# A change to a kernel

A Trainium2 kernel in raw Bass. Each change is traced through the code before it is run; then its result is given, and at the end why.

## The inputs

From the reference program:

~~~python
kernel_name = 'mk_recurrent_d1_jaxref_r4_7b965c'
~~~

The reference program's inputs, by name, type and shape:

~~~text
L0_attn_x: float32 [4, 1024, 256]
L0_attn_time_mix_k: float32 [256]
L0_attn_time_mix_v: float32 [256]
L0_attn_time_mix_r: float32 [256]
L0_attn_time_decay: float32 [256]
L0_attn_time_first: float32 [256]
L0_attn_Wk: float32 [256, 256]
L0_attn_Wv: float32 [256, 256]
L0_attn_Wr: float32 [256, 256]
L0_attn_Wo: float32 [256, 256]
L0_attn_ln_w: float32 [256]
L0_attn_ln_b: float32 [256]
L0_ffn_router_weight: float32 [8, 256]
L0_ffn_correction_bias: float32 [8]
L0_ffn_w_gate: float32 [8, 256, 128]
L0_ffn_w_up: float32 [8, 256, 128]
L0_ffn_w_down: float32 [8, 128, 256]
L0_ffn_sw_gate: float32 [256, 128]
L0_ffn_sw_up: float32 [256, 128]
L0_ffn_sw_down: float32 [128, 256]
~~~

## The kernel

This version passes the check below. Parts that the changes do not touch are left out, as marked.

~~~python
from contextlib import ExitStack
import concourse.bass as bass
from concourse import mybir
F32 = mybir.dt.float32
F32R = mybir.dt.float32r
BF16 = mybir.dt.bfloat16
I32 = mybir.dt.int32
U32 = mybir.dt.uint32
ALU = mybir.AluOpType
ACT = mybir.ActivationFunctionType
AX = mybir.AxisListType
ds = bass.ds
P = 128
BATCH, SEQ, C = 4, 1024, 256
TOKENS = BATCH * SEQ
KC = C // P
EXPERTS, INNER, TOPK = 8, 128, 2
TILES = TOKENS // P
GROUP = 512
GT = GROUP // P
GROUPS = TOKENS // GROUP
ROW = C + 2
SORTED_TILES = TOKENS * TOPK // P + EXPERTS
SORTED_ROWS = SORTED_TILES * P
EW = 2 * KC * INNER + C
SHARED = EXPERTS
LN_EPS = 1e-5
OUT_OF_RANGE = float(TOKENS * TOPK)
REMOVED = -1e30
XRING, YRING = 8, 8
# ... lines 31 to 43 left out
def gated_time_mix_kernel(nc, x, vectors, bias, router, wk_wo, wr_wv, expert_w, out):
    sorted_rows = nc.dram_tensor("sorted_rows", [SORTED_ROWS, ROW], F32).ap()
    expert_rows = nc.dram_tensor("expert_rows", [TOKENS * TOPK, C], F32).ap()
    x_tiles = x.rearrange("b (j p) c -> p (b j) c", p=P)
    out_tiles = out.rearrange("b (j p) c -> p (b j) c", p=P)
    expert_tiles = expert_rows.rearrange("(j p k) c -> p j (k c)", p=P, k=TOPK)
    with ExitStack() as ctx:
        def sb(name, shape, dt=F32):
            return ctx.enter_context(nc.sbuf_tensor(name, shape, dt))
        def sem(name):
            return ctx.enter_context(nc.semaphore(name))
        rows = sb("rows", [P, TILES, ROW])
        shared_out = sb("shared_out", [P, TILES * C])
        wx_hi = sb("wx_hi", [P, EXPERTS + 1, EW], F32R)
        wx_lo = sb("wx_lo", [P, EXPERTS + 1, EW], F32R)
# ... lines 59 to 66 stand in the diff
        mid_lo = sb("mid_lo", [P, 2, GROUP], F32R)
        xring = sb("xring", [P, XRING, ROW])
        pad_row = sb("pad_row", [P, ROW])
        dest = sb("dest", [P, XRING], U32)
        vec = sb("vec", [P, 7, KC])
        mk, mv, mr, v_decay, v_first, ln_w, ln_b = range(7)
        bias_sb = sb("bias_sb", [P, EXPERTS])
        router_f = sb("router_f", [P, KC, EXPERTS])
        decay = sb("decay", [P, KC])
        first = sb("first", [P, KC])
        stats = sb("stats", [P, TILES, 6])
        mean = sb("mean", [P, TILES])
        var = sb("var", [P, TILES])
        rstd = sb("rstd", [P, TILES])
        rstd2 = sb("rstd2", [P, TILES])
        tmp_a = sb("tmp_a", [P, TILES])
        tmp_b = sb("tmp_b", [P, TILES])
        ident = sb("ident", [P, P])
        before = sb("before", [P, P], BF16)
# ... lines 86 to 88 left out
        weight1 = sb("weight1", [P, TILES])
        weight2 = sb("weight2", [P, TILES])
# ... lines 91 to 95 left out
        scratch = sb("scratch", [P, 8196])
# ... lines 97 to 99 left out
        stage = scratch[:, 0:9 * EW].rearrange("p (e w) -> p e w", e=9)
        silu_g = scratch[:, 9 * EW:9 * EW + GROUP]
        h_shared = scratch[:, 9 * EW + GROUP:9 * EW + 2 * GROUP]
        GK = KC * GROUP
        z = scratch[:, 0:GK].rearrange("p (t c) -> p t c", t=GT)
        xt = [scratch[:, GK + h * KC * (GROUP + 1):GK + (h + 1) * KC * (GROUP + 1)].rearrange(
            "p (k t) -> p k t", k=KC) for h in range(2)]
        at = GK + 2 * KC * (GROUP + 1)
        diff = [scratch[:, at:at + GK], sb("diff_odd", [P, GK])[:]]
        mix_k = scratch[:, at + GK:at + 2 * GK]
        rwkv = scratch[:, at + 2 * GK:at + 3 * GK]
        y_new = scratch[:, at + 3 * GK:at + 4 * GK]
        r_gate = scratch[:, at + 4 * GK:at + 5 * GK]
# ... lines 113 to 126 stand in the diff
        rows_kept = sem("rows_kept")
        vec_in, router_in, shared_in = sem("vec_in"), sem("router_in"), sem("shared_in")
        attn_in, experts_in, wa_in = sem("attn_in"), sem("experts_in"), sem("wa_in")
        pads_out = sem("pads_out")
# ... lines 131 to 138 stand in the diff
        shared_w_set, params_set = sem("shared_w_set"), sem("params_set")
        dve_step = sem("dve_step")
        var_eps, root_set, norm_set = sem("var_eps"), sem("root_set"), sem("norm_set")
        rstd2_set = sem("rstd2_set")
        xn_set, t_done, thi_set, tlo_set = sem("xn_set"), sem("t_done"), sem("thi_set"), sem("tlo_set")
# ... lines 144 to 149 stand in the diff
        mix_k_set, mix_r_set, mix_v_set = sem("mix_k_set"), sem("mix_r_set"), sem("mix_v_set")
        k_hi_set, k_lo_set, k_done = sem("k_hi_set"), sem("k_lo_set"), sem("k_done")
        r_done, r_set, v_done = sem("r_done"), sem("r_set"), sem("v_done")
        scan_set, k_read, v_read, rwkv_set = sem("scan_set"), sem("k_read"), sem("v_read"), sem("rwkv_set")
        rwhi_set, rwlo_set, y_done = sem("rwhi_set"), sem("rwlo_set"), sem("y_done")
        last_set = sem("last_set")
        y_copied, s_set = sem("y_copied"), sem("s_set")
        e_t_done, e_hi_set, e_lo_set, e_gu_done = sem("e_t_done"), sem("e_hi_set"), sem("e_lo_set"), sem("e_gu_done")
        e_silu_set, e_h_set, e_ht_done = sem("e_silu_set"), sem("e_h_set"), sem("e_ht_done")
        e_hhi_set, e_hlo_set, e_down_done = sem("e_hhi_set"), sem("e_hlo_set"), sem("e_down_done")
        e_y_set = [sem("e_y_even_set"), sem("e_y_odd_set")]
        dest_set, scatter_ready = sem("dest_set"), sem("scatter_ready")
        part_set, routed_set, sum_set, silu_y_set = sem("part_set"), sem("routed_set"), sem("sum_set"), sem("silu_y_set")
        gated_set, out_set = sem("gated_set"), sem("out_set")
        block = ctx.enter_context(nc.Block())
        def f32(ap):
            return ap.bitcast(F32)
        @block.sync
        def _(sp):
# ... lines 169 to 179 left out
            sp.dma_start(sorted_rows.rearrange("(i p) c -> p i c", p=P),
                         pad_row[:].unsqueeze(1).to_broadcast([P, SORTED_TILES, ROW])).then_inc(pads_out, 16)
            for g in range(GROUPS):
                sp.wait_ge(scattered[g], 16 * TOPK * GT)
            sp.wait_ge(r_done, 2 * GROUPS)
            sp.wait_ge(v_done, 2 * GROUPS)
            def load_sorted(i, slot, reused):
                if reused:
                    sp.wait_ge(e_t_done, i - XRING + 1)
                    sp.wait_ge(dest_set, i - XRING + 1)
# ... lines 190 to 220 stand in the diff
            nc.gpsimd.memset(pad_row[:, C:C + 1], OUT_OF_RANGE).then_inc(pad_set, 1)
            nc.gpsimd.memset(pad_row[:, C + 1:C + 2], -1.0).then_inc(pad_set, 1)
            nc.gpsimd.memset(ident[:], 0.0).then_inc(const_set, 1)
            nc.gpsimd.memset(ones[:], 1.0).then_inc(const_set, 1)
# ... lines 225 to 239 left out
            def difference(g):
                b = g % 2
                pool.wait_ge(xt_set, 2 * g + 2)
                if g >= 2:
                    pool.wait_ge(mix_v_set, 2 * g - 2)
                if b == 1:
                    nc.gpsimd.tensor_copy(xt[1][:, :, 0:1], xt[0][:, :, GROUP:GROUP + 1]).then_inc(edge_set, 1)
                    pool.wait_ge(edge_set, g // 2 + 1)
                nc.gpsimd.tensor_tensor(diff[b].rearrange("p (k t) -> p k t", k=KC), xt[b][:, :, 1:GROUP + 1],
                                        xt[b][:, :, 0:GROUP], ALU.subtract).then_inc(diff_set, 1)
            def add_y(g):
                pool.wait_ge(scattered[g], 16 * TOPK * GT)
                pool.wait_ge(y_copied, 2 * g + 2)
                row = rows[:, g * GT:(g + 1) * GT, 0:C]
                nc.gpsimd.tensor_tensor(row, y_new.rearrange("p (t c) -> p t c", t=GT), row,
                                        ALU.add).then_inc(s_set, 1)
            pool.wait_ge(edge_zero, 1)
            difference(0)
            difference(1)
            pool.wait_ge(pads_out, 16)
# ... lines 260 to 275 stand in the diff
                pool.sem_inc(scatter_ready, 1)
                nc.gpsimd.indirect_dma_start(
                    expert_rows, bass.IndirectOffsetOnAxis(ap=dest[:, r:r + 1], axis=0),
                    yring[:, r % YRING, :], None, bounds_check=last_row,
                    oob_is_err=False).then_inc(yring_out[r % YRING], 16)
            last_row = pool.to_reg(TOKENS * TOPK - 1)
# ... lines 282 to 296 stand in the diff
            def shared_group(g, b, first_, last_):
                if not last_:
                    if not first_:
                        act.wait_ge(logit_done, g)
                        act.wait_ge(up_done, g)
                    t_hi(g + 1, 1 - b)
                act.wait_ge(xn_set, g * GT + GT)
                nc.scalar.copy(rows[:, ds(g * GT, GT), 0:C], x_norm[:, b * GT:(b + 1) * GT, :]).then_inc(rows_kept, 1)
# ... lines 305 to 307 left out
                nc.scalar.activation(silu_g, bank[:, 2, :], ACT.Silu).then_inc(silu_set, 1)
                if first_:
                    act.wait_ge(experts_in, 32)
                nc.scalar.copy(wx_hi[:, ds(g, 1)], stage[:, ds(g, 1)]).then_inc(experts_hi_set, 1)
                act.wait_ge(h_set, g + 1)
                nc.scalar.copy(mid_hi[:, b, :], h_shared).then_inc(hhi_set, 1)
                if not first_:
                    shared_store(g - 1)
            def shared_store(g):
                act.wait_ge(down_done, g + 1)
# ... lines 318 to 323 stand in the diff
            with act.Fori(0, (GROUPS - 2) // 2) as k:
# ... lines 325 to 337 stand in the diff
            def set_xt(g, b):
                act.wait_ge(zt_done, g + 1)
                for k in range(KC):
                    nc.scalar.activation(xt[b][:, k, 1:GROUP + 1], bank[:, k, :], ACT.Identity,
                                         bias=vec[:, ln_b, k:k + 1], scale=vec[:, ln_w, k:k + 1]).then_inc(xt_set, 1)
            def k_hi(g):
                act.wait_ge(mix_k_set, 2 * g + 2)
                nc.scalar.copy(in_hi[:, 0, :], mix_k).then_inc(k_hi_set, 1)
# ... lines 346 to 359 left out
            def mix_group(g, b, before_=True, before2=True, after1=True, after2=True):
# ... lines 361 to 372 left out
                if after1:
                    act.wait_ge(k_done, g + 1)
                    k_hi(g + 1)
                if before_:
# ... lines 377 to 382 stand in the diff
            set_z(1)
            act.wait_ge(logit_done, GROUPS)
            k_hi(0)
# ... lines 386 to 395 left out
            def step(s, u, half, peeled=False):
# ... lines 397 to 403 left out
                if has(1):
# ... lines 405 to 407 left out
                    nc.scalar.activation(silu_t[:, (u - 1) % 2, :], bank[:, 2 + (u - 1) % 2, 0:INNER],
                                         ACT.Silu).then_inc(e_silu_set, 1)
                if has(2):
                    act.wait_ge(e_ht_done, s - 1)
                    if has(4):
                        act.wait_ge(e_down_done, s - 3)
                    nc.scalar.copy(mid_hi[:, u % 2, 0:INNER], bank[:, 4 + u % 2, 0:INNER]).then_inc(e_hhi_set, 1)
                if has(3) and (u - 3) % 2 == 0:
                    act.wait_ge(e_down_done, s - 2)
                    if has(3 + YRING):
                        act.wait_ge(yring_out[(u - 3) % YRING], 2 * (s - 3 - (u - 3) % YRING))
# ... lines 419 to 434 stand in the diff
            scores, choice, best = et(1), et(2), et(3)
            half = EXPERTS // 2
            dve.wait_ge(score_set, 1)
            dve.wait_ge(vec_in, 32)
            link(nc.vector.tensor_tensor(choice, scores, bias_sb[:].unsqueeze(2).to_broadcast([P, EXPERTS, TILES]), ALU.add))
# ... lines 440 to 462 left out
            small = route_tmp[7].rearrange("p (x t) -> p x t", x=8)
            is_one, tmp = (et(8), et(9)), et(10)
            for n in range(TOPK):
                top = small[:, 0]
                link(nc.vector.tensor_reduce(top, best.rearrange("p e t -> p t e"), AX.X, ALU.max))
                link(nc.vector.tensor_tensor(tmp, best, top.unsqueeze(1).to_broadcast([P, EXPERTS, TILES]), ALU.is_equal))
                link(nc.vector.tensor_tensor(tmp, tmp, prefer, ALU.mult))
                link(nc.vector.tensor_reduce(top, tmp.rearrange("p e t -> p t e"), AX.X, ALU.max))
                link(nc.vector.tensor_tensor(is_one[n], tmp, top.unsqueeze(1).to_broadcast([P, EXPERTS, TILES]), ALU.is_equal))
                if n == 0:
# ... lines 473 to 486 stand in the diff
            dve.wait_ge(counted, 1)
            within, total = bank[:, 7, 0:ET], bank[:, 7, ET:2 * ET]
            link(nc.vector.tensor_tensor_scan(route_tmp[13], route_tmp[12], total, 0.0, ALU.mult, ALU.add))
            cnt = small[:, 5, 0:EXPERTS]
            tiles = small[:, 6, 0:EXPERTS]
            ends = small[:, 6, EXPERTS:2 * EXPERTS]
# ... lines 493 to 504 left out
            link(nc.vector.tensor_tensor(place, place, starts.unsqueeze(2).to_broadcast([P, EXPERTS, TILES]), ALU.add))
            for n, to in enumerate((place1, place2)):
                link(nc.vector.tensor_tensor(tmp, is_one[n], place, ALU.mult))
                link(nc.vector.tensor_reduce(small[:, 1 + n], tmp.rearrange("p e t -> p t e"), AX.X, ALU.add))
# ... lines 509 to 517 stand in the diff
                link(nc.vector.tensor_scalar(weight_at[:, lo:lo + n], small[:, 7, 0:n], float(EXPERTS - 1), float(EW),
                                             ALU.min, ALU.mult))
            dve.sem_inc(places_set, 1)
        @block.vector
        def _(dve):
            steps = [0]
            def link(ins):
                steps[0] += 1
# ... lines 526 to 538 stand in the diff
            link(nc.vector.tensor_tensor(tmp_a[:], stats[:, :, 1], stats[:, :, 4], ALU.subtract))
            link(nc.vector.tensor_tensor(tmp_a[:], tmp_a[:], tmp_a[:], ALU.mult))
            link(nc.vector.tensor_scalar(tmp_a[:], tmp_a[:], 0.25, None, ALU.mult))
            link(nc.vector.tensor_tensor(tmp_b[:], stats[:, :, 2], stats[:, :, 5], ALU.add))
            link(nc.vector.scalar_tensor_tensor(var[:], tmp_b[:], 1.0 / C, tmp_a[:], ALU.mult, ALU.add))
            def inverse_root(to, n):
                dve.wait_ge(root_set, n)
                link(nc.vector.reciprocal(to[:], tmp_b[:]))
                link(nc.vector.tensor_tensor(tmp_b[:], to[:], to[:], ALU.mult))
                link(nc.vector.tensor_tensor(tmp_b[:], tmp_b[:], tmp_a[:], ALU.mult))
                link(nc.vector.tensor_scalar(tmp_b[:], tmp_b[:], -0.5, 1.5, ALU.mult, ALU.add))
# ... lines 550 to 558 stand in the diff
                    dve.wait_ge(rows_kept, g - 1)
                for t in tiles:
                    nc.vector.tensor_scalar(x_norm[:, b * GT + t, :], rows[:, g * GT + t, 0:C],
                                            mean[:, ds(g * GT + t, 1)], rstd[:, ds(g * GT + t, 1)],
                                            ALU.subtract, ALU.mult).then_inc(xn_set, 1)
            def t_lo(g, b):
                dve.wait_ge(thi_set, g + 1)
                nc.vector.tensor_tensor(in_lo[:, b, :], bank[:, 0:2, :].rearrange("p a c -> p (a c)"),
                                        f32(in_hi[:, b, :]), ALU.subtract).then_inc(tlo_set, 1)
            def shared_group(g, b, first_, last_, xn_ahead=True):
# ... lines 569 to 579 left out
                nc.vector.tensor_tensor(h_shared, bank[:, 3, :], silu_g, ALU.mult).then_inc(h_set, 1)
                if xn_ahead:
                    set_xn(g + 2, b, range(GT // 2, GT))
                dve.wait_ge(hhi_set, g + 1)
                if not first_:
                    dve.wait_ge(down_done, g)
# ... lines 586 to 604 stand in the diff
                shared_group(2 * k + 2, 0, False, False)
# ... lines 606 to 615 stand in the diff
                    nc.vector.scalar_tensor_tensor(to[:, cols], diff[b][:, cols], vec[:, which, k:k + 1],
                                                   xt[b][:, k, 0:GROUP], ALU.mult, ALU.add).then_inc(done, 1)
            def k_lo(g):
# ... lines 619 to 624 stand in the diff
                    dve.wait_ge(v_done, 2 * g + k + 1)
                    cols = slice(k * GROUP, (k + 1) * GROUP)
                    nc.vector.tensor_tensor(rwkv[:, cols], rwkv[:, cols], bank[:, 4 + k, :],
                                            ALU.mult).then_inc(v_read, 1)
                for k in range(KC):
# ... lines 630 to 632 left out
                    nc.vector.tensor_tensor(rwkv[:, cols], rwkv[:, cols], r_gate[:, cols],
                                            ALU.mult).then_inc(rwkv_set, 1)
# ... lines 635 to 638 left out
            def scan(g, b, before_):
# ... lines 640 to 650 left out
                for k in range(KC):
                    cols = slice(k * GROUP, (k + 1) * GROUP)
                    nc.vector.scalar_tensor_tensor(rwkv[:, cols], rwkv[:, cols], first[:, k:k + 1],
                                                   bank[:, 2 + k, :], ALU.mult, ALU.add).then_inc(k_read, 1)
            def mix_group(g, b, before_=True, after1=True):
# ... lines 656 to 658 left out
                mixture(mix_v, mix_v_set, mv, g, b)
                if after1:
                    dve.wait_ge(diff_set, g + 2)
                    mixture(mix_k, mix_k_set, mk, g + 1, 1 - b)
# ... lines 663 to 672 stand in the diff
                mix_group(2 * k + 2, 0)
            mix_group(GROUPS - 1, 1, after1=False)
            finish_rwkv(GROUPS - 1)
            def step(s, u, half, peeled=False):
                def has(d):
                    return not peeled or 0 <= s - d < SORTED_TILES
                if has(0):
                    dve.wait_ge(e_hi_set, s + 1)
                    nc.vector.tensor_tensor(in_lo[:, u % 2, 0:C], bank[:, u % 2, 0:C], f32(in_hi[:, u % 2, 0:C]),
                                            ALU.subtract).then_inc(e_lo_set, 1)
# ... lines 683 to 688 left out
                if has(2):
                    dve.wait_ge(e_hhi_set, s - 1)
                    nc.vector.tensor_tensor(mid_lo[:, u % 2, 0:INNER], bank[:, 4 + u % 2, 0:INNER],
                                            f32(mid_hi[:, u % 2, 0:INNER]), ALU.subtract).then_inc(e_hlo_set, 1)
                if has(3):
# ... lines 694 to 697 left out
                    nc.vector.scalar_tensor_tensor(dest[:, slot:slot + 1], xring[:, slot, C + 1:C + 2],
                                                   my_place[:, ds(s - 3, 1)], xring[:, slot, C:C + 1],
                                                   ALU.is_equal, ALU.add).then_inc(dest_set, 1)
                if has(3) and (u - 3) % 2 == 1:
# ... lines 702 to 725 stand in the diff
            def product(out_ap, hi_l, lo_l, hi_r, lo_r, first_, last_, lolo=False):
                nc.tensor.matmul(out_ap, hi_l, hi_r, start=first_, stop=False)
                nc.tensor.matmul(out_ap, hi_l, lo_r, start=False, stop=False)
                if lolo:
                    nc.tensor.matmul(out_ap, lo_l, lo_r, start=False, stop=False)
                return nc.tensor.matmul(out_ap, lo_l, hi_r, start=False, stop=last_)
            def transposes(g, b):
                pe.wait_ge(xn_set, GT * (g + 1))
                for k in range(KC):
                    for t in range(GT):
                        mm = nc.tensor.transpose(bank[:, k, t * P:(t + 1) * P],
                                                 x_norm[:, b * GT + t, k * P:(k + 1) * P], ident[:])
                mm.then_inc(t_done, 1)
            def gate_up(g, b):
                pe.wait_ge(thi_set, g + 1)
                pe.wait_ge(tlo_set, g + 1)
                for n, done in ((0, gate_done), (1, up_done)):
                    for k in range(KC):
                        cols = slice((2 * k + n) * INNER, (2 * k + n + 1) * INNER)
                        tok = slice(k * GROUP, (k + 1) * GROUP)
                        mm = product(bank[:, 2 + n, :], wx_hi[:, SHARED, cols], wx_lo[:, SHARED, cols],
                                     in_hi[:, b, tok], in_lo[:, b, tok], k == 0, k == KC - 1)
                    mm.then_inc(done, 1)
            def down(g, b):
# ... lines 750 to 752 left out
                for t in range(GT):
                    tok = slice(t * P, (t + 1) * P)
                    mm = product(bank[:, 5 + t // 2, (t % 2) * C:(t % 2 + 1) * C],
                                 mid_hi[:, b, tok], mid_lo[:, b, tok],
                                 wx_hi[:, SHARED, EW - C:EW], wx_lo[:, SHARED, EW - C:EW], True, True)
                mm.then_inc(down_done, 1)
            def logits(g, b, first_):
                if not first_:
                    pe.wait_ge(logit_read, g)
# ... lines 762 to 769 stand in the diff
                    pe.wait_ge(thi_set, g + 1)
                    pe.wait_ge(tlo_set, g + 1)
                    transposes(g + 1, 1 - b)
                if not first_:
                    pe.wait_ge(silu_set, g)
                    pe.wait_ge(h_set, g)
# ... lines 776 to 780 left out
            pe.wait_ge(shared_w_set, 2)
            shared_group(0, 0, True, False)
            with pe.Fori(0, (GROUPS - 2) // 2) as k:
                shared_group(2 * k + 1, 1, False, False)
# ... lines 785 to 800 stand in the diff
                    tok = slice(k * GROUP, (k + 1) * GROUP)
                    mm = product(bank[:, 2 + d, :], wa_hi[:, 0, k, cols], wa_lo[:, 0, k, cols],
                                 in_hi[:, 0, tok], in_lo[:, 0, tok], k == 0, k == KC - 1)
                return mm
            def project(w, d, bank_no, mixed):
                for k in range(KC):
                    mm = nc.tensor.matmul(bank[:, bank_no, :], wa[:, w, k, d * P:(d + 1) * P],
                                          mixed[:, k * GROUP:(k + 1) * GROUP], start=k == 0, stop=k == KC - 1)
                return mm
            def y_out(g, pair):
                for t in range(2):
                    for k in range(KC):
                        tok = slice((2 * pair + t) * P, (2 * pair + t + 1) * P)
                        mm = product(bank[:, 7 if pair == 0 else 0, t * C:(t + 1) * C],
# ... lines 815 to 817 left out
            def mix_group(g, b, before_=True, before2=True, after1=True):
# ... lines 819 to 827 left out
                for d in range(KC):
                    mm = project_k(d)
                mm.then_inc(k_done, 1)
                for d in range(KC):
# ... lines 832 to 834 left out
                    project(0, d, 6, mix_r).then_inc(r_done, 1)
# ... lines 836 to 841 left out
                        y_out(g - 1, d)
                pe.wait_ge(mix_v_set, 2 * g + 2)
                if before_:
# ... lines 845 to 851 stand in the diff
            pe.wait_ge(down_free, GROUPS + 1)
            mix_group(0, 0, before_=False, before2=False)
            mix_group(1, 1, before2=False)
            with pe.Fori(0, (GROUPS - 4) // 2) as k:
# ... lines 856 to 876 left out
            def step(s, u, half, peeled=False):
                def has(d):
                    return not peeled or 0 <= s - d < SORTED_TILES
                if has(0):
# ... lines 881 to 884 left out
                    for k in range(KC):
                        mm = nc.tensor.transpose(bank[:, u % 2, k * P:(k + 1) * P],
                                                 xring[:, slot, k * P:(k + 1) * P], ident[:])
                    mm.then_inc(e_t_done, 1)
                if has(1):
# ... lines 890 to 894 left out
                    for k in range(KC):
                        tok = slice(k * P, (k + 1) * P)
                        mm = product(bank[:, 2 + b, 0:2 * INNER], in_hi[:, b, tok], in_lo[:, b, tok],
# ... lines 898 to 942 left out
~~~

## The check

Each version is built for the chip and then run in the instruction-level simulator with its race detector on. The run must end, and the outputs must be finite and agree with the reference within bounds. A version can fail by a data race, a semaphore race, a deadlock, NaN or inf, wrong values, a read of memory that it has not written, or a refusal by the build. The simulator fills memory that was never written with NaN and refuses most reads of bytes that still belong to an earlier tile. The race detector takes semaphore waits and drains, with what follows from them, as order. Queue order serves between TensorE's matmuls and transposes, except in the row-tile case below; on another engine it does not order a compute instruction's write after an earlier compute instruction's read, whatever the distance. It also counts as data races, when nothing orders them, two engines on one PSUM bank and 32-partition quadrant, reads included; two matmuls from different row tiles of one tiling mode into one bank and quadrant; and two Pool instructions in which different Q7 cores both read or both write the same 16 partitions, the cores being counted from each operand's start partition. A wait on an engine's compute instruction covers its earlier compute instructions. Most reads of SBUF or PSUM bytes last written under another tensor's name are refused, padding included.

## Change 1, to the kernel above

~~~diff
--- before.py
+++ after.py
@@ -59,8 +59,7 @@
         wa_hi = sb("wa_hi", [P, 2, KC, C], F32R)
         wa_lo = sb("wa_lo", [P, 2, KC, C], F32R)
         wa = sb("wa", [P, 2, KC, C])
-        wr_hi = sb("wr_hi", [P, KC, EXPERTS], F32R)
-        wr_lo = sb("wr_lo", [P, KC, EXPERTS], F32R)
+        wr = sb("wr", [P, KC, 2, EXPERTS], F32R)
         in_hi = sb("in_hi", [P, 2, KC * GROUP], F32R)
         in_lo = sb("in_lo", [P, 2, KC * GROUP], F32R)
         mid_hi = sb("mid_hi", [P, 2, GROUP], F32R)
@@ -113,14 +112,23 @@
         xring_flat = xring[:].rearrange("p r c -> p (r c)")
         mix_r, mix_v = xring_flat[:, 0:GK], xring_flat[:, GK:2 * GK]
         ET = EXPERTS * TILES
-        route_tmp = [scratch[:, at + GK + n * ET:at + GK + (n + 1) * ET] for n in range(15)]
+        extra = sb("extra", [P, 2, ET])
+        rwkv_parts, y_parts, v_parts = [[a[:, n * ET:(n + 1) * ET] for n in range(4)] for a in (rwkv, y_new, mix_v)]
+        route_tmp = {1: y_parts[0], 8: y_parts[1], 9: y_parts[2], 7: y_parts[3],
+                     2: rwkv_parts[0], 3: rwkv_parts[1], 4: rwkv_parts[2], 5: rwkv_parts[3],
+                     6: v_parts[0], 11: v_parts[1], 12: v_parts[2], 13: v_parts[3],
+                     10: extra[:, 0], 14: extra[:, 1]}
         logit = scratch[:, 9 * EW + 2 * GROUP:9 * EW + 2 * GROUP + ET]
+        logit_low = extra[:, 0, 0:GT * EXPERTS].rearrange("p (e t) -> p e t", e=EXPERTS)
         silu_t = scratch[:, 7172:7172 + 2 * INNER].rearrange("p (b i) -> p b i", b=2)
         h_t = scratch[:, 7172 + 2 * INNER:7172 + 4 * INNER].rearrange("p (b i) -> p b i", b=2)
         yring = scratch[:, 0:YRING * C].rearrange("p (r c) -> p r c", r=YRING)
-        y_pair = scratch[:, 0:4 * GK].rearrange("p (b t c) -> p b t c", b=2, t=GT)
-        x_again = scratch[:, 4 * GK:6 * GK].rearrange("p (b t c) -> p b t c", b=2, t=GT)
-        acc = scratch[:, 6 * GK:7 * GK].rearrange("p (t c) -> p t c", t=GT)
+        x_again = scratch[:, YRING * C:YRING * C + 6 * GK].rearrange("p (g t c) -> p g t c", g=6, t=GT)
+        x_again_last = scratch[:, 0:2 * GK].rearrange("p (g t c) -> p g t c", g=2, t=GT)
+        X_EARLY = 5
+        y_slots = [w[:].rearrange("p e w -> p (e w)").bitcast(F32)[:, 0:6 * GK].rearrange(
+            "p (n t c) -> p n t c", n=3, t=GT) for w in (wx_hi, wx_lo)]
+        acc = [xring_flat[:, b * GK:(b + 1) * GK].rearrange("p (t c) -> p t c", t=GT) for b in range(2)]
         x_norm = xring[:, :, 0:C]
         bank = ctx.enter_context(nc.psum_tensor("bank", [P, 8, GROUP], F32))
         x_in = [sem(f"x_in{c}") for c in range(4)]
@@ -131,8 +139,9 @@
         scattered = [sem(f"scattered{g}") for g in range(GROUPS)]
         xring_in = [sem(f"xring_in{r}") for r in range(XRING)]
         yring_out = [sem(f"yring_out{r}") for r in range(YRING)]
-        y_in = [sem(f"y_in{b}") for b in range(2)]
-        out_out = [sem(f"out_out{b}") for b in range(2)]
+        x_again_in = [sem(f"x_again_in{n}") for n in range(4)]
+        y_in = [sem(f"y_in{n}") for n in range(6)]
+        out_out = sem("out_out")
         pad_set, const_set, edge_zero = sem("pad_set"), sem("const_set"), sem("edge_zero")
         attn_hi_set, attn_lo_set = sem("attn_hi_set"), sem("attn_lo_set")
         experts_hi_set, experts_lo_set = sem("experts_hi_set"), sem("experts_lo_set")
@@ -144,6 +153,7 @@
         gate_done, up_done, silu_set, h_set = sem("gate_done"), sem("up_done"), sem("silu_set"), sem("h_set")
         hhi_set, hlo_set, down_done, down_free = sem("hhi_set"), sem("hlo_set"), sem("down_done"), sem("down_free")
         logit_done, logit_read = sem("logit_done"), sem("logit_read")
+        logit_low_set = sem("logit_low_set")
         score_set, chosen_set, counted, places_set = sem("score_set"), sem("chosen_set"), sem("counted"), sem("places_set")
         z_set, zt_done, xt_set = sem("z_set"), sem("zt_done"), sem("xt_set")
         edge_set, diff_set = sem("edge_set"), sem("diff_set")
@@ -190,31 +200,35 @@
                 sp.dma_start(xring[:, slot, :], sorted_rows[ds(i * P, P), :]).then_inc(xring_in[slot], 16)
             for r in range(XRING):
                 load_sorted(r, r, False)
+            sp.wait_ge(s_set, GROUPS)
+            sp.dma_start(x_again[:, 0:X_EARLY].rearrange("p g t c -> p (g t) c"),
+                         x_tiles[:, 0:X_EARLY * GT, :]).then_inc(x_again_in[0], 16)
             with sp.Fori(0, SORTED_TILES // XRING - 1) as k:
                 for r in range(XRING):
                     load_sorted(k * XRING + XRING + r, r, True)
             for n in range(YRING):
                 sp.wait_ge(yring_out[n], 16 * (SORTED_TILES // YRING))
-            def load_group(g, b, reused):
-                if reused:
-                    sp.wait_ge(out_set, g - 1)
-                sp.dma_start(y_pair[:, b], expert_tiles[:, ds(g * GT, GT), :]).then_inc(y_in[b], 16)
-                if reused:
-                    sp.wait_ge(out_out[b], 8 * (g - b))
-                sp.dma_start(x_again[:, b], x_tiles[:, ds(g * GT, GT), :]).then_inc(y_in[b], 16)
-            def store_group(g, b):
+            def load_y(g, b, n):
+                sp.dma_start(y_slots[b][:, n], expert_tiles[:, ds(g * GT, GT), :]).then_inc(y_in[g % 6], 16)
+            def store_group(g, b, from_):
                 sp.wait_ge(out_set, g + 1)
-                sp.dma_start(out_tiles[:, ds(g * GT, GT), :], x_again[:, b]).then_inc(out_out[b], 16)
-            load_group(0, 0, False)
-            load_group(1, 1, False)
-            with sp.Fori(0, GROUPS // 2 - 1) as k:
+                sp.dma_start(out_tiles[:, ds(g * GT, GT), :], from_).then_inc(out_out, 16)
+            sp.wait_ge(e_down_done, SORTED_TILES)
+            for g in range(6):
+                load_y(g, g % 2, g // 2)
+                if g == 1:
+                    sp.dma_start(x_again[:, 5], x_tiles[:, 5 * GT:6 * GT, :]).then_inc(x_again_in[1], 16)
+            for g in (6, 7):
+                sp.dma_start(x_again_last[:, g - 6], x_tiles[:, g * GT:(g + 1) * GT, :]).then_inc(x_again_in[g - 4], 16)
+            for g in (6, 7):
+                sp.wait_ge(routed_set, GT * (g - 5))
+                load_y(g, g % 2, 0)
+            with sp.Fori(0, 3) as k:
                 for b in range(2):
-                    store_group(2 * k + b, b)
-                    load_group(2 * k + 2 + b, b, True)
+                    store_group(2 * k + b, b, x_again[:, ds(2 * k + b, 1)].rearrange("p g t c -> p (g t) c"))
             for b in range(2):
-                store_group(GROUPS - 2 + b, b)
-            for b in range(2):
-                sp.wait_ge(out_out[b], 16 * (GROUPS // 2))
+                store_group(6 + b, b, x_again_last[:, b])
+            sp.wait_ge(out_out, 16 * GROUPS)
         @block.gpsimd
         def _(pool):
             nc.gpsimd.memset(pad_row[:, 0:C], 0.0).then_inc(pad_set, 1)
@@ -260,16 +274,17 @@
             pool.wait_ge(places_set, 3)
             pool.wait_ge(rows_kept, GROUPS)
             for g in range(GROUPS):
+                if g >= 2:
+                    add_y(g - 2)
+                if 1 <= g < GROUPS - 1:
+                    difference(g + 1)
                 for t in range(g * GT, (g + 1) * GT):
                     for place in (place1, place2):
                         nc.gpsimd.indirect_dma_start(
                             sorted_rows, bass.IndirectOffsetOnAxis(ap=place[:, t:t + 1], axis=0),
                             rows[:, t, :], None).then_inc(scattered[g], 16)
-                if 1 <= g < GROUPS - 1:
-                    difference(g + 1)
-                if g >= 1:
-                    add_y(g - 1)
-            add_y(GROUPS - 1)
+            for g in range(GROUPS - 2, GROUPS):
+                add_y(g)
             def scatter(i, r, first_half):
                 pool.wait_ge(e_y_set[r % 2], first_half)
                 pool.wait_ge(dest_set, i + 1)
@@ -282,15 +297,24 @@
             with pool.Fori(0, SORTED_TILES // XRING) as k:
                 for r in range(XRING):
                     scatter(k * XRING + r, r, k * (XRING // 2) + r // 2 + 1)
+            for g in range(GROUPS):
+                to = x_again[:, g] if g < 6 else x_again_last[:, g - 6]
+                pool.wait_ge(x_again_in[max(0, g - X_EARLY + 1)], 16)
+                pool.wait_ge(gated_set, g + 1)
+                nc.gpsimd.tensor_tensor(to, to, acc[g % 2], ALU.add).then_inc(out_set, 1)
         @block.scalar
         def _(act):
             act.dma_start(vec[:], vectors).then_inc(vec_in, 16)
             act.dma_start(bias_sb[:], bias).then_inc(vec_in, 16)
             act.dma_start(router_f[:], router).then_inc(router_in, 16)
             act.sem_inc(down_free, 1)
-            for n in range(2):
+            act.wait_ge(vec_in, 32)
+            nc.scalar.activation(decay[:], vec[:, v_decay, :], ACT.Sigmoid).then_inc(params_set, 1)
+            nc.scalar.activation(first[:], vec[:, v_first, :], ACT.Exp).then_inc(params_set, 1)
+            def root(n):
                 act.wait_ge(var_eps, n + 1)
                 nc.scalar.activation(tmp_b[:], tmp_a[:], ACT.Sqrt).then_inc(root_set, 1)
+            root(0)
             def t_hi(g, b):
                 act.wait_ge(t_done, g + 1)
                 nc.scalar.copy(in_hi[:, b, :], bank[:, 0:2, :]).then_inc(thi_set, 1)
@@ -318,6 +342,7 @@
                 act.wait_ge(attn_lo_set, 1)
                 nc.scalar.copy(shared_out[:, ds(g * GT * C, GT * C)], bank[:, 5:7, :]).then_inc(down_free, 1)
             t_hi(0, 0)
+            root(1)
             act.wait_ge(attn_in, 16)
             nc.scalar.copy(wa_hi[:], attn_stage).then_inc(attn_hi_set, 1)
             shared_group(0, 0, True, False)
@@ -325,13 +350,10 @@
                 shared_group(2 * k + 1, 1, False, False)
                 shared_group(2 * k + 2, 0, False, False)
             shared_group(GROUPS - 1, 1, False, True)
+            act.wait_ge(logit_read, GROUPS)
+            act.wait_ge(h_set, GROUPS)
+            nc.scalar.activation(route_tmp[1], logit, ACT.Sigmoid).then_inc(score_set, 1)
             shared_store(GROUPS - 1)
-            act.wait_ge(logit_read, GROUPS)
-            act.wait_ge(experts_lo_set, EXPERTS)
-            nc.scalar.activation(route_tmp[1], logit, ACT.Sigmoid).then_inc(score_set, 1)
-            act.wait_ge(vec_in, 32)
-            nc.scalar.activation(decay[:], vec[:, v_decay, :], ACT.Sigmoid).then_inc(params_set, 1)
-            nc.scalar.activation(first[:], vec[:, v_first, :], ACT.Exp).then_inc(params_set, 1)
             def set_z(g):
                 for t in range(GT):
                     nc.scalar.mul(z[:, t, :], rows[:, g * GT + t, 0:C], rstd2[:, ds(g * GT + t, 1)]).then_inc(z_set, 1)
@@ -377,6 +399,7 @@
                     copy_y(g - 1, 1, not before2)
             act.wait_ge(rstd2_set, 1)
             act.wait_ge(rows_kept, GROUPS)
+            act.wait_ge(experts_lo_set, EXPERTS)
             set_z(0)
             set_xt(0, 0)
             act.wait_ge(zt_done, 1)
@@ -419,16 +442,32 @@
                     nc.scalar.copy(yring[:, (u - 3) % YRING, :], bank[:, 6, 0:C]).then_inc(e_y_set[0], 1)
             act.wait_ge(v_done, 2 * GROUPS)
             run_steps(act, step)
-            def gate_group(g, b):
-                act.wait_ge(y_in[b], 16 * g + 32 - 16 * b)
+            def gate_silu(g, b):
+                act.wait_ge(sum_set, g + 1)
+                nc.scalar.activation(acc[b], acc[b], ACT.Silu).then_inc(silu_y_set, 1)
+            def gate_part(g, b, n, reused):
+                act.wait_ge(y_in[g % 6], 16 * (g // 6 + 1))
+                if reused:
+                    act.wait_ge(out_set, g - 1)
                 for t in range(GT):
-                    nc.scalar.mul(y_pair[:, b, t, 0:C], y_pair[:, b, t, 0:C],
+                    nc.scalar.mul(acc[b][:, t, :], y_slots[b][:, ds(n, 1), t, 0:C].rearrange("p n c -> p (n c)"),
                                   weight1[:, ds(g * GT + t, 1)]).then_inc(part_set, 1)
-                act.wait_ge(sum_set, g + 1)
-                nc.scalar.activation(acc, acc, ACT.Silu).then_inc(silu_y_set, 1)
-            with act.Fori(0, GROUPS // 2) as k:
-                for b in range(2):
-                    gate_group(2 * k + b, b)
+            gate_part(0, 0, 0, False)
+            gate_part(1, 1, 0, False)
+            gate_silu(0, 0)
+            gate_part(2, 0, 1, True)
+            gate_silu(1, 1)
+            gate_part(3, 1, 1, True)
+            gate_silu(2, 0)
+            gate_part(4, 0, 2, True)
+            gate_silu(3, 1)
+            gate_part(5, 1, 2, True)
+            gate_silu(4, 0)
+            gate_part(6, 0, 0, True)
+            gate_silu(5, 1)
+            gate_part(7, 1, 0, True)
+            gate_silu(6, 0)
+            gate_silu(7, 1)
         def route(dve, link):
             def et(n):
                 return route_tmp[n].rearrange("p (e t) -> p e t", e=EXPERTS)
@@ -473,14 +512,6 @@
                     link(nc.vector.scalar_tensor_tensor(best, is_one[0], REMOVED, best, ALU.mult, ALU.add))
             chosen = route_tmp[11].bitcast(BF16)[:, 0:ET]
             nc.vector.tensor_tensor(chosen, route_tmp[8], route_tmp[9], ALU.add).then_inc(chosen_set, 1)
-            for n in range(TOPK):
-                link(nc.vector.tensor_tensor(tmp, is_one[n], scores, ALU.mult))
-                link(nc.vector.tensor_reduce(small[:, 1 + n], tmp.rearrange("p e t -> p t e"), AX.X, ALU.add))
-            link(nc.vector.tensor_tensor(small[:, 3], small[:, 1], small[:, 2], ALU.add))
-            link(nc.vector.tensor_scalar(small[:, 3], small[:, 3], 1e-20, None, ALU.add))
-            link(nc.vector.reciprocal(small[:, 4], small[:, 3]))
-            nc.vector.tensor_tensor(weight1[:], small[:, 1], small[:, 4], ALU.mult)
-            nc.vector.tensor_tensor(weight2[:], small[:, 2], small[:, 4], ALU.mult)
             keep = et(12)
             nc.vector.memset(keep[:, :, 1:TILES], 1.0)
             link(nc.vector.memset(keep[:, :, 0:1], 0.0))
@@ -509,9 +540,22 @@
                 nc.vector.tensor_copy(to[:], small[:, 1 + n]).then_inc(places_set, 1)
             nc.vector.tensor_copy(rows[:, :, C + 1], small[:, 2])
             nc.vector.tensor_scalar(rows[:, :, C], my_place[:, 0:TILES], 2.0, None, ALU.mult).then_inc(places_set, 1)
+        def route_rest(dve, link):
+            scores, tmp = route_tmp[1].rearrange("p (e t) -> p e t", e=EXPERTS), route_tmp[10].rearrange("p (e t) -> p e t", e=EXPERTS)
+            is_one = [route_tmp[n].rearrange("p (e t) -> p e t", e=EXPERTS) for n in (8, 9)]
+            small = route_tmp[7].rearrange("p (x t) -> p x t", x=8)
+            ends = small[:, 6, EXPERTS:2 * EXPERTS]
+            for n in range(TOPK):
+                link(nc.vector.tensor_tensor(tmp, is_one[n], scores, ALU.mult))
+                link(nc.vector.tensor_reduce(small[:, 1 + n], tmp.rearrange("p e t -> p t e"), AX.X, ALU.add))
+            link(nc.vector.tensor_tensor(small[:, 3], small[:, 1], small[:, 2], ALU.add))
+            link(nc.vector.tensor_scalar(small[:, 3], small[:, 3], 1e-20, None, ALU.add))
+            link(nc.vector.reciprocal(small[:, 4], small[:, 3]))
+            nc.vector.tensor_tensor(weight1[:], small[:, 1], small[:, 4], ALU.mult)
+            nc.vector.tensor_tensor(weight2[:], small[:, 2], small[:, 4], ALU.mult)
             after = route_tmp[14].rearrange("p (e t) -> p e t", e=EXPERTS)
-            for lo in (0, 32, 64):
-                n = min(32, SORTED_TILES - lo)
+            for lo in range(0, SORTED_TILES, TILES):
+                n = min(TILES, SORTED_TILES - lo)
                 link(nc.vector.tensor_tensor(after[:, :, 0:n], tile_no[:, lo:lo + n].unsqueeze(1).to_broadcast([P, EXPERTS, n]),
                                              ends.unsqueeze(2).to_broadcast([P, EXPERTS, n]), ALU.is_ge))
                 link(nc.vector.tensor_reduce(small[:, 7, 0:n], after[:, :, 0:n].rearrange("p e t -> p t e"), AX.X, ALU.add))
@@ -526,13 +570,18 @@
                 ins.then_inc(dve_step, 1)
                 dve.wait_ge(dve_step, steps[0])
             dve.wait_ge(router_in, 16)
-            link(nc.vector.tensor_copy(wr_hi[:], router_f[:]))
-            nc.vector.tensor_tensor(wr_lo[:], router_f[:], f32(wr_hi[:]), ALU.subtract).then_inc(shared_w_set, 1)
+            link(nc.vector.tensor_copy(wr[:, :, 0], router_f[:]))
+            nc.vector.tensor_tensor(wr[:, :, 1], router_f[:], f32(wr[:, :, 0]), ALU.subtract).then_inc(shared_w_set, 1)
             for c in range(4):
                 n = TILES // 4
                 dve.wait_ge(x_in[c], 16)
-                with dve.Fori(c * n, (c + 1) * n) as t:
+                for t in range(c * n, (c + 1) * n):
                     nc.vector.bn_stats(stats[:, t, :], rows[:, t, 0:C]).then_inc(norm_set, 1)
+                if c == 1:
+                    dve.wait_ge(shared_in, 16)
+                    link(nc.vector.tensor_copy(wx_hi[:, SHARED], stage[:, SHARED]))
+                    nc.vector.tensor_tensor(wx_lo[:, SHARED], stage[:, SHARED], f32(wx_hi[:, SHARED]),
+                                            ALU.subtract).then_inc(shared_w_set, 1)
             dve.wait_ge(norm_set, TILES)
             link(nc.vector.tensor_tensor(tmp_a[:], stats[:, :, 1], stats[:, :, 4], ALU.add))
             link(nc.vector.tensor_scalar(mean[:], tmp_a[:], 0.5, None, ALU.mult))
@@ -550,9 +599,12 @@
                 link(nc.vector.tensor_tensor(to[:], to[:], tmp_b[:], ALU.mult))
             nc.vector.tensor_scalar(tmp_a[:], var[:], LN_EPS, None, ALU.add).then_inc(var_eps, 1)
             inverse_root(rstd, 1)
-            link(nc.vector.tensor_tensor(tmp_a[:], var[:], rstd[:], ALU.mult))
-            link(nc.vector.tensor_tensor(tmp_a[:], tmp_a[:], rstd[:], ALU.mult))
-            link(nc.vector.tensor_scalar(tmp_a[:], tmp_a[:], LN_EPS, None, ALU.add))
+            def second_norm():
+                link(nc.vector.tensor_tensor(tmp_a[:], var[:], rstd[:], ALU.mult))
+                link(nc.vector.tensor_tensor(tmp_a[:], tmp_a[:], rstd[:], ALU.mult))
+                nc.vector.tensor_scalar(tmp_a[:], tmp_a[:], LN_EPS, None, ALU.add).then_inc(var_eps, 1)
+                inverse_root(rstd2, 2)
+                dve.sem_inc(rstd2_set, 1)
             def set_xn(g, b, tiles=range(GT), reused=True):
                 if reused:
                     dve.wait_ge(t_done, g - 1)
@@ -586,19 +638,15 @@
                 nc.vector.tensor_tensor(mid_lo[:, b, :], h_shared, f32(mid_hi[:, b, :]),
                                         ALU.subtract).then_inc(hlo_set, 1)
                 dve.wait_ge(logit_done, g + 1)
-                nc.vector.tensor_copy(
-                    logit.rearrange("p (e t) -> p e t", e=EXPERTS)[:, :, ds(g * GT, GT)],
-                    bank[:, 4, 0:GT * EXPERTS].rearrange("p (t e) -> p e t", e=EXPERTS)).then_inc(logit_read, 1)
+                parts = bank[:, 4, 0:GT * 2 * EXPERTS].rearrange("p (t h e) -> p h e t", h=2, e=EXPERTS)
+                nc.vector.tensor_copy(logit_low, parts[:, 1]).then_inc(logit_low_set, 1)
+                dve.wait_ge(logit_low_set, g + 1)
+                nc.vector.tensor_tensor(logit.rearrange("p (e t) -> p e t", e=EXPERTS)[:, :, ds(g * GT, GT)],
+                                        parts[:, 0], logit_low, ALU.add).then_inc(logit_read, 1)
             set_xn(0, 0, reused=False)
             set_xn(1, 1, reused=False)
-            dve.sem_inc(var_eps, 1)
-            inverse_root(rstd2, 2)
-            dve.sem_inc(rstd2_set, 1)
-            dve.wait_ge(shared_in, 16)
-            link(nc.vector.tensor_copy(wx_hi[:, SHARED], stage[:, SHARED]))
-            nc.vector.tensor_tensor(wx_lo[:, SHARED], stage[:, SHARED], f32(wx_hi[:, SHARED]),
-                                    ALU.subtract).then_inc(shared_w_set, 1)
             t_lo(0, 0)
+            second_norm()
             shared_group(0, 0, True, False)
             with dve.Fori(0, (GROUPS - 4) // 2) as k:
                 shared_group(2 * k + 1, 1, False, False)
@@ -606,10 +654,6 @@
             shared_group(GROUPS - 3, 1, False, False)
             shared_group(GROUPS - 2, 0, False, False, xn_ahead=False)
             shared_group(GROUPS - 1, 1, False, True, xn_ahead=False)
-            dve.wait_ge(experts_lo_set, EXPERTS)
-            nc.vector.memset(xt[0][:, :, 0:1], 0.0).then_inc(edge_zero, 1)
-            route(dve, link)
-            dve.wait_ge(params_set, 2)
             def mixture(to, done, which, g, b):
                 for k in range(KC):
                     cols = slice(k * GROUP, (k + 1) * GROUP)
@@ -619,6 +663,14 @@
                 dve.wait_ge(k_hi_set, g + 1)
                 nc.vector.tensor_tensor(in_lo[:, 0, :], mix_k, f32(in_hi[:, 0, :]),
                                         ALU.subtract).then_inc(k_lo_set, 1)
+            dve.wait_ge(experts_lo_set, EXPERTS)
+            nc.vector.memset(xt[0][:, :, 0:1], 0.0).then_inc(edge_zero, 1)
+            route(dve, link)
+            dve.wait_ge(params_set, 2)
+            dve.wait_ge(diff_set, 1)
+            mixture(mix_k, mix_k_set, mk, 0, 0)
+            mixture(mix_r, mix_r_set, mr, 0, 0)
+            k_lo(0)
             def finish_rwkv(g):
                 for k in range(KC):
                     dve.wait_ge(k_read, 2 * g + k + 1)
@@ -663,10 +715,7 @@
                     dve.wait_ge(r_done, 2 * g + 2)
                     mixture(mix_r, mix_r_set, mr, g + 1, 1 - b)
                     k_lo(g + 1)
-            dve.wait_ge(diff_set, 1)
-            mixture(mix_k, mix_k_set, mk, 0, 0)
-            mixture(mix_r, mix_r_set, mr, 0, 0)
-            k_lo(0)
+            route_rest(dve, link)
             mix_group(0, 0, before_=False)
             with dve.Fori(0, (GROUPS - 2) // 2) as k:
                 mix_group(2 * k + 1, 1)
@@ -702,24 +751,24 @@
                     dve.wait_ge(e_down_done, s - 2)
                     nc.vector.tensor_copy(yring[:, (u - 3) % YRING, :], bank[:, 7, 0:C]).then_inc(e_y_set[1], 1)
             run_steps(dve, step)
-            def gate_group(g, b):
+            def gate_sum(g, b, n):
                 for t in range(GT):
                     dve.wait_ge(part_set, g * GT + t + 1)
-                    nc.vector.scalar_tensor_tensor(acc[:, t, :], y_pair[:, b, t, C:2 * C],
-                                                   weight2[:, ds(g * GT + t, 1)], y_pair[:, b, t, 0:C],
+                    nc.vector.scalar_tensor_tensor(acc[b][:, t, :], y_slots[b][:, n, t, C:2 * C],
+                                                   weight2[:, g * GT + t:g * GT + t + 1], acc[b][:, t, :],
                                                    ALU.mult, ALU.add).then_inc(routed_set, 1)
                 dve.wait_ge(routed_set, g * GT + GT)
-                flat = acc.rearrange("p t c -> p (t c)")
-                nc.vector.tensor_tensor(flat, flat, shared_out[:, ds(g * GT * C, GT * C)], ALU.add).then_inc(sum_set, 1)
+                flat = acc[b].rearrange("p t c -> p (t c)")
+                nc.vector.tensor_tensor(flat, flat, shared_out[:, g * GT * C:(g + 1) * GT * C], ALU.add).then_inc(sum_set, 1)
+            def gate_product(g, b):
                 dve.wait_ge(silu_y_set, g + 1)
-                nc.vector.tensor_tensor(acc, acc, rows[:, ds(g * GT, GT), 0:C], ALU.mult).then_inc(gated_set, 1)
-                dve.wait_ge(gated_set, g + 1)
-                nc.vector.tensor_tensor(x_again[:, b], x_again[:, b], acc, ALU.add).then_inc(out_set, 1)
-                dve.wait_ge(out_set, g + 1)
+                nc.vector.tensor_tensor(acc[b], acc[b], rows[:, g * GT:(g + 1) * GT, 0:C], ALU.mult).then_inc(gated_set, 1)
             dve.wait_ge(s_set, GROUPS)
-            with dve.Fori(0, GROUPS // 2) as k:
-                for b in range(2):
-                    gate_group(2 * k + b, b)
+            for g in range(GROUPS):
+                gate_sum(g, g % 2, g // 2 % 3)
+                if g >= 1:
+                    gate_product(g - 1, (g - 1) % 2)
+            gate_product(GROUPS - 1, 1)
         @block.tensor
         def _(pe):
             pe.wait_ge(const_set, 6)
@@ -762,8 +811,10 @@
                 for t in range(GT):
                     for k in range(KC):
                         tok = slice(k * GROUP + t * P, k * GROUP + (t + 1) * P)
-                        mm = product(bank[:, 4, t * EXPERTS:(t + 1) * EXPERTS], in_hi[:, b, tok], in_lo[:, b, tok],
-                                     wr_hi[:, k, :], wr_lo[:, k, :], k == 0, k == KC - 1, lolo=True)
+                        out_ap = bank[:, 4, t * 2 * EXPERTS:(t + 1) * 2 * EXPERTS]
+                        both = wr[:, k].rearrange("p h e -> p (h e)")
+                        nc.tensor.matmul(out_ap, in_hi[:, b, tok], both, start=k == 0, stop=False)
+                        mm = nc.tensor.matmul(out_ap, in_lo[:, b, tok], both, start=False, stop=k == KC - 1)
                 mm.then_inc(logit_done, 1)
             def shared_group(g, b, first_, last_):
                 if not last_:
@@ -785,16 +836,17 @@
                 shared_group(2 * k + 2, 0, False, False)
             shared_group(GROUPS - 1, 1, False, True)
             down(GROUPS - 1, 1)
+            def z_transposes(g):
+                pe.wait_ge(z_set, GT * (g + 1))
+                for k in range(KC):
+                    for t in range(GT):
+                        mm = nc.tensor.transpose(bank[:, k, t * P:(t + 1) * P], z[:, t, k * P:(k + 1) * P], ident[:])
+                mm.then_inc(zt_done, 1)
+            z_transposes(0)
             pe.wait_ge(chosen_set, 1)
             chosen = route_tmp[11].bitcast(BF16)[:, 0:ET]
             nc.tensor.matmul(bank[:, 7, 0:ET], before[:], chosen, start=True, stop=True)
             nc.tensor.matmul(bank[:, 7, ET:2 * ET], ones[:], chosen, start=True, stop=True).then_inc(counted, 1)
-            def z_transposes(g):
-                pe.wait_ge(z_set, GT * (g + 1))
-                for k in range(KC):
-                    for t in range(GT):
-                        mm = nc.tensor.transpose(bank[:, k, t * P:(t + 1) * P], z[:, t, k * P:(k + 1) * P], ident[:])
-                mm.then_inc(zt_done, 1)
             def project_k(d):
                 for k in range(KC):
                     cols = slice(d * P, (d + 1) * P)
@@ -845,7 +897,6 @@
                     pe.wait_ge(v_read, 2 * g)
                 for d in range(KC):
                     project(1, d, 4 + d, mix_v).then_inc(v_done, 1)
-            z_transposes(0)
             pe.wait_ge(attn_lo_set, 1)
             pe.wait_ge(wa_in, 16)
             pe.wait_ge(logit_read, GROUPS)
~~~

### Trace

1. The diff, in order.
 - `wr` merges `wr_hi`/`wr_lo`. `extra` is added.
 - `route_tmp` moves onto `rwkv`, `y_new`, `mix_v` and `extra`. `x_again`, `x_again_last`, `y_slots` (over `wx_hi`/`wx_lo`) and `acc` (over `xring`) are re-placed.
 - Semaphores: `x_again_in[4]`, `y_in[6]`, one `out_out`, `logit_low_set`.
 - SP: early x load, new y loads and stores.
 - Pool: `add_y`, `difference` and the scatters are reordered, and the final add moves here.
 - ACT: parameters first, `root(0)`/`root(1)` split, sigmoid earlier, unrolled gate.
 - DVE: `route_rest` split off, `second_norm` later, first mixtures earlier, two-part logit read, gate split.
 - PE: logits in 16 columns, `z_transposes(0)` earlier.

2. Space. GK = 1024 and ET = 256. `x_again` ends at 2048 + 6144 = 8192 of 8196. A y slot set takes 6144 of 6912 floats per partition. For the SBUF total in bytes, the large tensors are 33024 + 32768 + 55296 + 12288 + 128 + 16384 + 8192 + 8256 + 1032 + 32784 + 4096 + 2048 = 206296. The small printed ones add 2760, giving 209056. The Trainium skill's SBUF page leaves about 208 KiB, so about 3,800 bytes remain for hidden small tensors. `place1`, `place2`, `my_place`, `tile_no`, `weight_at` and `ones` need about 1.4 KB, and a full-size `prefer` would add 1 KB. That fits, though the hidden lines prevent an exact total.

3. Logits. Per t, four matmuls go to `bank[:, 4, 16t:16t+16]`, with start only at k = 0. That start clears the bank's bits, but earlier t groups are already complete, and k = 1 adds on its own columns. (hi+lo)·hi and (hi+lo)·lo are then summed, so the value is right. Does `logit_low` of group g+1 overwrite bytes that the previous `tensor_tensor` still reads? DVE first waits `logit_done` g+2. PE issued those logits after `logit_read` g+1, which that `tensor_tensor` raises. Ordered. The add takes one PSUM input only.

4. `route_tmp` aliases. `stage` covers 0..6912, `silu_g` 6912..7424, `h_shared` 7424..7936, `logit` 7936..8192. `route_tmp[1]` is 6148..6404, inside `stage[SHARED]`, whose readers are DVE instructions before `h_set` 8, which ACT waits for. So dropping the `experts_lo_set` wait there leaves nothing open: expert stages end at 6144. Parts 2..5 (5124..6148) touch expert stages, but DVE waits `experts_lo_set` before `route`. Part 7 (6916..7172) lies on `silu_g`, read by DVE's own `h_shared` product; the `score_set` wait covers it. `v_parts` cover `xring_flat` 1024..2048, on `x_norm`. The last ACT read there precedes `score_set`, and the PE transposes precede `logit_done` 8. `z` and `xt` writes on ACT now follow their own `experts_lo_set` wait.

5. `route_rest` runs after `mixture(mix_k)`, `mixture(mix_r)` and `k_lo(0)`. Do these destroy scores, `is_one` or `small`? `mix_k` is 4100..5124 and `mix_r` is `xring_flat` 0..1024; the kept parts are 6148..7172. ACT writes `y_new` only after group 0's `rwkv`, which DVE produces after `route_rest`. Row 6 (`ends`) is not rewritten. `small[:, 1+n]` was read by unlinked copies, but the first link in `route_rest` waits past them. Whether left-out route lines overwrite `route_tmp[1]`, or use an index 0 the dict lacks, is not printed.

6. `places_set` gets 2 from the place copies, 1 from the `rows` write and 1 from the final `sem_inc`. Pool waits for 3, all in `route`. The fourth now comes from `route_rest`, which waits on nothing external. `k_lo(0)` before it needs `k_hi(0)`, which needs `set_z(1)` and `mix_k_set` 2, both available.

7. Early PE transposes. `z_transposes(0)` writes banks 0 and 1; readers `t_hi(7)` and `t_lo(7)` were waited on in `gate_up(7)`. Is there a cycle with `chosen_set`? ACT reaches `set_z(0)` through `logit_read`, `h_set`, `down_done` 8 and `rstd2_set`; none needs `chosen_set`. No cycle.

8. Norms. `root(0)` answers `var_eps` 1. `t_hi(0,0)` comes next, then `root(1)` on `var_eps` 2. DVE does `t_lo(0,0)`, then `second_norm`. Its `tmp_a` write follows `root_set` 1, and `inverse_root` reads follow `root_set` 2. Parameters follow `vec_in` 32. Shared weights still raise `shared_w_set` to 2.

9. Pool order. Old: D2 A0 D3 A1 …; new: D2, scatter 1, A0, D3, scatter 2, A1, …. The adds and differences keep their order. `add_y(0)` needs `y_copied` 2, from ACT's group 1, needing D2 only. Each add still waits for `scattered[g]`. The last pass is A5, scatter 7, A6, A7.

10. Early x load: 2048..7168 over `xt`, `diff[0]`, `mix_k`, `rwkv`, `y_new`. SP waits `v_done` 16, `r_done` 16 and `s_set` 8; the last Pool add follows `y_copied` 16, itself after the last rwkv reads. `yring` stays below 2048 and `silu_t` starts at 7172. Slot 5 (7168..8192) crosses `silu_t`/`h_t`, and loads after `e_down_done` 72. `x_again_last` on `yring` follows all `yring_out` at 144.

11. `y_slots` over expert weights. `load_y` follows `e_down_done` 72, and PE matmuls complete in order, so all weight reads are done. Group 6 reuses slot 0 after `routed_set` 4; group 7 after 8. Those DVE reads follow the `part_set` values of the ACT reads. `y_in[0]` rises from 16 to 32 only after the first wait passed; `gate_part(6)` waits for 32. The bytes stay under the names `wx_hi`/`wx_lo`.

12. `acc` over `xring`. Does ACT's first write meet sorted rows still being read? `y_in[0]` implies SP's waits on `e_down_done` (transposes) and `yring_out` (Pool scatters after `dest_set` 72). Both readers are done. Reuse at g waits `out_set` g-1, which is Pool's read of group g-2.

13. Gate by hand. ACT: part0, part1, silu0, part2 (`out_set` 1), silu1, part3 (`out_set` 2). DVE: sum0, sum1, product0, sum2, product1, sum3. Pool's out0 follows product0, releasing part2; product1 follows sum2 and releases part3. At the end, part7 waits `out_set` 6, from product5 after sum6, which needs part6; silu6 and silu7 follow. SP's y loads precede its stores, and none depends on a store. Pool waits `x_again_in` index 0 for g ≤ 4, then 1, 2, 3, matching the loads. `out_out` is awaited only at its total, 128. Pool touches SBUF only.

14. Forecast. The riskiest new access is `acc` and `y_slots` laid over `xring` and the expert weights, closed by `sp.wait_ge(e_down_done, SORTED_TILES)` with the `yring_out` waits. Residual risk sits in unprinted route lines and the narrow SBUF margin. No fault is found, and a pass is expected.

Verdict before the run: it passes the check (chance of passing: 82 in 100).

### Result

The version passed the check.

## Why change 1 passed

A near version failed with a semaphore race:

~~~text
SemaphoreRace: Activation (I-1268) waits for semaphore $137 y_in0 >= 16, which can be met by SP (I-204) (incremented it to 16) and also by SP (I-209) (incremented it to 48): on hardware the wait may pass after either.
~~~

From that version to this one (the hunks that bear on the fault; 3 others are left out):

~~~diff
--- before.py
+++ after.py
@@ -140,6 +140,6 @@
         xring_in = [sem(f"xring_in{r}") for r in range(XRING)]
         yring_out = [sem(f"yring_out{r}") for r in range(YRING)]
-        x_again_in = sem("x_again_in")
-        y_in = [sem(f"y_in{b}") for b in range(2)]
+        x_again_in = [sem(f"x_again_in{n}") for n in range(4)]
+        y_in = [sem(f"y_in{n}") for n in range(6)]
         out_out = sem("out_out")
         pad_set, const_set, edge_zero = sem("pad_set"), sem("const_set"), sem("edge_zero")
@@ -210,5 +210,5 @@
                 sp.wait_ge(yring_out[n], 16 * (SORTED_TILES // YRING))
             def load_y(g, b, n):
-                sp.dma_start(y_slots[b][:, n], expert_tiles[:, ds(g * GT, GT), :]).then_inc(y_in[b], 16)
+                sp.dma_start(y_slots[b][:, n], expert_tiles[:, ds(g * GT, GT), :]).then_inc(y_in[g % 6], 16)
             def store_group(g, b, from_):
                 sp.wait_ge(out_set, g + 1)
@@ -447,5 +447,5 @@
                 nc.scalar.activation(acc[b], acc[b], ACT.Silu).then_inc(silu_y_set, 1)
             def gate_part(g, b, n, reused):
-                act.wait_ge(y_in[b], 8 * (g - b) + 16)
+                act.wait_ge(y_in[g % 6], 16 * (g // 6 + 1))
                 if reused:
                     act.wait_ge(out_set, g - 1)
~~~

The easiest place to break is the run of y loads. SP issues groups 0 to 5 with no wait on any of them, so several are in flight together. `load_y` raises `y_in[g % 6]`, so each of those six has its own semaphore. Only groups 6 and 7 reuse one. Group 6 is issued after `sp.wait_ge(routed_set, GT * (g - 5))`, i.e. 4. The four `routed_set` steps follow group 0's `part_set` steps on ACT, which come after ACT's wait for `y_in[0]` at 16. Group 7 waits for 8 in the same way, behind group 1. Each later wait asks for 32.

The near version used `y_in[b]`. Groups 0, 2, 4 and 6 raised `y_in0` to 16, 32, 48 and 64, the first three with nothing between them. The message names the wait for 16 as met by the increment to 16 or the one to 48, likely the loads of groups 0 and 4. The rule behind the message: an increment that a wait does not count must be ordered after that wait, or after the increments that it counts. The Trainium skill's DMA page gives the chip's reason: two DMAs in flight on one semaphore can fill its count before the first has landed. That harm was not run here.

The trace in hindsight. The forecast was right. Step 11 decided it: `y_in[0]` goes from 16 to 32 only after the first wait passed, and `gate_part(6)` waits for 32. Step 13 matches the `x_again_in` indices 0, 1, 2, 3 to the loads.

Recounted: 206296 + 2760 = 209056 bytes, about 3,800 below the limit of about 212,800; `routed_set` 4 and 8; `yring_out` 144; `out_out` 128.

Steps 2 and 5 rested on left-out lines: the small tensors, and the route lines that could use a missing index of `route_tmp` or overwrite `route_tmp[1]`. The pass settles both for the simulator's check. The last step ranked the aliasing of `acc` and `y_slots` as riskiest; the near version broke at the semaphores instead.

To carry over. When a change lets several DMA loads be in flight at once, list every increment of each semaphore that they raise. For each one that is reused and is not awaited only at its total, find the wait that puts the second load behind the consumer's wait on the first, or behind the first load's own increment.
